# A change to a kernel

A Trainium2 kernel in Tile. Each change is traced through the code before it is run; then its result is given, and at the end why.

## The kernel

This version passes the check below. Parts that the changes do not touch are left out, as marked.

~~~python
from contextlib import ExitStack, contextmanager
from heapq import heappop, heappush
from itertools import chain, islice
import numpy as np
import concourse.bass as bass
import concourse.tile as tile
from concourse import mybir
from concourse._compat import with_exitstack
F32 = mybir.dt.float32
BF16 = mybir.dt.bfloat16
F16 = mybir.dt.float16
F8 = mybir.dt.float8e5
AF = mybir.ActivationFunctionType
ALU = mybir.AluOpType
PSUM = bass.MemoryType.PSUM
DRAM = bass.MemoryType.DRAM
NB, C, HW, L = 4, 96, 64, 4096
T, W = 1024, 512
NT, NW = L // T, L // W
DIN, NS0, RK = 192, 16, 6
NS1, NDIR = 8, 4
HID = 192
NF = 64
NHEAD, HD = 6, 16
FF = 384
EPS = 1e-5
def in_psum(index):
    return index % 3 != 2
def shape_constants():
# ... lines 30 to 59 left out
    out["c_selq"] = np.tile(sel, (2, 1, 1))
# ... lines 61 to 86 left out
    def cols(a):
        return np.asarray(a).reshape(-1, C).T
    def halves(a):
        return np.asarray(a).reshape(-1, 2, C).transpose(2, 0, 1).reshape(C, -1)
# ... lines 91 to 97 left out
    def both(n, f):
        return np.concatenate([f(w[q + n + x]) for x in s], 1)
# ... lines 100 to 114 left out
    def split(a):
        q = a[..., 128:, :]
        return np.stack([a[..., :128, :], np.concatenate([q, q], -2)], -2)
# ... lines 118 to 131 left out
    xq = np.stack([w[q + "xproj_w" + x] for x in s], 0)
# ... lines 133 to 152 left out
class Work:
    def __init__(self, steps, count, due):
        self.steps, self.count, self.due = steps, count, due
        self.taken, self.since, self.done = 0, None, False
    def step(self):
        if not self.done:
            weight = next(self.steps, self)
            self.done = weight is self
            self.taken += 1 if self.done else weight or 1
    def pace(self, now):
        if self.since is None:
            self.since = now
        while not self.done and self.taken * (self.due - self.since) < self.count * (now - self.since + 1):
            self.step()
    def finish(self):
        while not self.done:
            self.step()
class Region:
    def __init__(self, ap):
        self.name = ap.tensor.name
        if ap.space == DRAM:
            pairs, rows = ap.ap, (0, 0)
            at = ap.offset
        else:
            (width, count), pairs = ap.ap[0], ap.ap[1:]
            rows = (ap.offset // width, ap.offset // width + count - 1)
            at = ap.offset % width
        span = [step * (n - 1) for step, n in pairs]
        self.box = rows + (at + sum(s for s in span if s < 0), at + sum(s for s in span if s > 0))
    def meets(self, o):
        a, b = self.box, o.box
        return a[0] <= b[1] and b[0] <= a[1] and a[2] <= b[3] and b[2] <= a[3]
    def covers(self, o):
        a, b = self.box, o.box
        return a[0] <= b[0] and b[1] <= a[1] and a[2] <= b[2] and b[3] <= a[3]
class Op:
    def __init__(self, index, engine):
        self.index, self.engine = index, engine
        self.calls, self.after, self.then, self.holds = [], set(), [], {}
        self.cost, self.land, self.ready, self.left = 0.0, 0.0, 0.0, 0
        self.table = self.form = None
class Engine:
    def __init__(self, plan, name):
        self._plan, self._name = plan, name
    def __getattr__(self, method):
        return lambda *a, **kw: self._plan.add(self._name, method, a, kw)
class Pool:
    def __init__(self, plan, pool, bufs, free):
        self.plan, self.pool, self.bufs, self.free, self.rings = plan, pool, bufs, free, {}
    def tile(self, shape, dtype, tag=None, name=None, bufs=None):
        tag = tag or name
        ring = self.rings.setdefault(tag, [0, []])
        n = ring[0] % (bufs or self.bufs)
        ring[0] += 1
        if n == len(ring[1]):
            ring[1].append(self.pool.tile(list(self.free.get(tag, shape)), dtype, name="%s_%d" % (tag, n)))
        t = ring[1][n]
        if tag in self.free:
            self.plan.open_tile(t, ring[1])
        if list(t.shape) != list(shape):
            n = 1
            for k in shape[1:]:
                n *= k
            t = t[0:shape[0], 0:n]
            if len(shape) == 3:
                t = t.rearrange("p (a b) -> p a b", b=shape[2])
        return t
class Hold:
    def __init__(self, ring):
        self.ring, self.ops, self.left, self.buffer = ring, [], 0, None
class Plan:
    TABLE = {AF.Exp: "exp", AF.Silu: "silu", AF.Softplus: "softplus"}
    SWITCH, TURN, SYNC = 1283.0, 100.0, 100.0
    def __init__(self, nc, least=180.0):
        self.nc, self.ops, self.seen, self.open, self.least = nc, [], {}, None, least
        self.holds = {}
        self.tensor, self.vector, self.scalar = (Engine(self, n) for n in ("tensor", "vector", "scalar"))
        self.gpsimd, self.sync = Engine(self, "gpsimd"), Engine(self, "sync")
    def pool(self, pool, bufs, free={}):
        return Pool(self, pool, bufs, free)
    def open_tile(self, t, ring):
        self.holds[t.tensor.name] = Hold(ring)
    @contextmanager
    def side_by_side(self, overlap=25.0):
        self.open, self.overlap = Op(len(self.ops), "tensor"), overlap
        yield
        op, self.open = self.open, None
        self.ops.append(op)
    def add(self, engine, method, a, kw):
        op = self.open or Op(len(self.ops), engine)
        assert op.engine == engine, (op.engine, engine)
# ... lines 244 to 271 left out
    def touch(self, op, region, write):
        writes, reads = self.seen.setdefault(region.name, ([], []))
        for old, by in writes + reads if write else writes:
            if by is not op and region.meets(old):
                op.after.add(by)
        if write:
            for old in (writes, reads):
                old[:] = [(r, by) for r, by in old if not region.covers(r) or by is op]
        (writes if write else reads).append((region, op))
    @staticmethod
    def columns(ap):
        n = 1
        for _, k in ap.ap[1:]:
            n *= k
        return n
# ... lines 287 to 310 left out
    def order(self):
# ... lines 312 to 331 left out
        while len(out) < len(self.ops):
            at, name = min(
                (clock[n] if can[n] else max(clock[n], wait[n][0][0]), n) for n in names if can[n] or wait[n]
            )
            while wait[name] and wait[name][0][0] <= at:
# ... lines 337 to 381 left out
    def run(self, tc):
        def placed(v, holds):
            hold = holds.get(v.tensor.name) if isinstance(v, bass.AP) else None
            return bass.AP(hold.buffer.tensor, v.offset, v.ap) if hold else v
        with tc.manual_schedule():
            for op in self.order():
                for method, a, kw in op.calls:
                    a = [placed(v, op.holds) for v in a]
                    kw = {n: placed(v, op.holds) for n, v in kw.items()}
                    getattr(getattr(self.nc, op.engine), method)(*a, **kw)
class Common:
    def __init__(self, ctx, tc, w):
        nc = self.nc = tc.nc
        self.tc = tc
        self.w = w
        cp = self.cp = ctx.enter_context(tc.tile_pool(name="common", bufs=1))
        nc.scalar.preload_act_table_set("exp_and_others")
        self.v96 = self.load(cp, "w_v96")
        self.mean_w = self.load(cp, "c_mean")
        self.center_w = self.load(cp, "c_center")
        self.ident = self.load(cp, "c_ident")
        self.mhalf = cp.tile([128, T // 128], F32, name="mhalf")
        nc.vector.memset(self.mhalf, -0.5)
    def load(self, pool, name):
        src = self.w[name]
        t = pool.tile(list(src.shape), F32, name=name)
        self.nc.sync.dma_start(out=t, in_=src)
        return t
    def vec(self, name, i=0):
        at, n = V96[name]
        return self.v96[:, at + i:at + i + 1]
    def vecs(self, name):
        at, n = V96[name]
        return self.v96[:, at:at + n]
    def rsqrt(self, pool, src, eps, name):
        nc = self.nc
        p, n = src.shape
        ve = pool.tile([p, n], F32, tag=name + "_e", name=name + "_e")
        nc.vector.tensor_scalar(ve, src, eps, None, ALU.add)
        rs = pool.tile([p, n], F32, tag=name, name=name)
        nc.gpsimd.tensor_tensor(rs, ve, self.mhalf[:p, 0:n], ALU.pow)
        return rs
    def layer_norm_steps(self, wk, ps, x, out, tag="mm", bufs=1):
# ... lines 425 to 427 left out
        sq = wk.tile([C, width], F32, tag="ln_sq", name="ln_sq", bufs=bufs)
        n = width // 128
        for at in range(0, width, W):
            cs = slice(at, at + W)
            mps = ps.tile([C, W], F32, tag=tag, name="ln_cent")
# ... lines 433 to 436 left out
        vps = ps.tile([128, n], F32, tag=tag, name="ln_var")
# ... lines 438 to 441 left out
        rs = self.rsqrt(wk, vps, EPS, "ln_rs")
        yield
        for at in range(0, width, W):
            cs = slice(at, at + W)
            rps = ps.tile([C, W], F32, tag=tag, name="ln_rstd")
# ... lines 447 to 453 left out
def split_steps(nc, x, parts, ps):
    p, n = x.shape
    for part in parts[0:2]:
        nc.scalar.copy(part, x)
        yield
        off = ps.tile([p, n], F32, tag="mm", name="off_ps")
        nc.scalar.copy(off, part)
        nc.vector.tensor_tensor(x, x, off, ALU.subtract)
        yield
    nc.scalar.copy(parts[2], x)
    yield
class Turn:
    rev = False
    def in_psum(self, index):
        return in_psum(index)
    def begin(self, q, yps):
        return False
class Unit:
    def __init__(self, turn, q, r, j, index, rows):
        self.turn, self.q, self.r, self.j, self.index, self.rows = turn, q, r, j, index, rows
        self.spread = turn.in_psum(index)
        self.first = index == 0
        self.round = []
        self.last = False
class Scan:
    LOOK = 5
    def __init__(self, k, rep, ps, n_state, red, bufs):
        self.k = k
        self.rep, self.ps, self.red, self.bufs = rep, ps, red, bufs
        self.ns, self.dl = n_state, 128 // n_state
        self.per = 32 // self.dl
        self.yps = None
    @property
    def nc(self):
        return self.k.nc
    def spread_states(self, src):
        return bass.AP(src.tensor, src.offset, [(T, self.ns), (0, self.dl), (1, T)])
    def spread_channels(self, src, j):
        at = src.offset + j * self.dl * T
        if self.ns == NS0:
            return bass.AP(src.tensor, at, [(0, self.ns), (T, self.dl), (1, T)])
        return bass.AP(src.tensor, at, [(T, self.dl), (0, self.ns), (1, T)])
    def units(self, turn, parts):
        out = []
        for q, groups in enumerate(parts):
            for r in range(self.per):
                new = []
                for g, rows in groups:
                    new.append(Unit(turn, q, r, g * self.per + r, len(out) + len(new), rows))
                    new[-1].round = new
                out += new
            out[-1].last = True
        return out
    def load(self, u):
        nc = self.nc
        u.d = self.rep.tile([128, T], F32, tag="sc_d", name="sc_d", bufs=self.bufs[0])
        nc.sync.dma_start(out=u.d, in_=self.spread_channels(u.turn.dd, u.j))
        if not u.spread:
            u.u = self.rep.tile([128, T], F32, tag="sc_u", name="sc_u", bufs=self.bufs[1])
            nc.sync.dma_start(out=u.u, in_=self.spread_channels(u.turn.ud, u.j))
    def decay(self, u):
        if not u.spread:
            u.s = self.ps.tile([128, T], F32, tag="s", name="s_ps", bufs=2)
            self.nc.scalar.activation(u.s, u.d, AF.Exp, scale=u.turn.acol(u.j))
        else:
            self.nc.scalar.activation(u.d, u.d, AF.Exp, scale=u.turn.acol(u.j))
    def inputs(self, u):
        u.s = self.ps.tile([128, T], F32, tag="s", name="s_ps", bufs=2)
        with self.nc.side_by_side(overlap=25.0 if self.halves(u) else 0.0):
            for h, (table, du) in enumerate(u.turn.spread(u)):
                self.nc.tensor.matmul(u.s[:, h * W:(h + 1) * W], table, du, start=True, stop=True)
    def halves(self, u):
        return u.turn.spread(u)[0][1].ap[0][1] <= 64
# ... lines 527 to 540 left out
    def outputs(self, u):
        u.c = self.rep.tile([128, T], F32, tag="sc_h", name="sc_h", bufs=self.bufs[2])
        self.nc.gpsimd.tensor_tensor(u.c, u.h, u.turn.bc[:, 1, :], ALU.mult)
    def reduce(self, us):
# ... lines 545 to 547 left out
        if r == 0:
            self.yps = self.ps.tile([128, T], F32, tag="y", name="y_ps", bufs=1)
# ... lines 550 to 564 left out
            def at(n):
                return units[n] if 0 <= n < len(units) else None
# ... lines 567 to 601 left out
def stage_mamba(ctx: ExitStack, k: Common, x: bass.AP, mid: bass.AP, bn: bass.AP):
    nc, tc = k.nc, k.tc
    wp = ctx.enter_context(tc.tile_pool(name="m_w", bufs=1))
    pl = Plan(nc)
    wk = pl.pool(ctx.enter_context(tc.tile_pool(name="m_wk", bufs=1)), 2)
    rep = pl.pool(ctx.enter_context(tc.tile_pool(name="m_rep", bufs=1)), 4)
    dr = pl.pool(ctx.enter_context(tc.tile_pool(name="m_dr", bufs=1, space=DRAM)), 3)
    ps = pl.pool(ctx.enter_context(tc.tile_pool(name="m_ps", bufs=1, space=PSUM)), 2, {"mm": [128, W]})
    NCH, CP = DIN // 8, 128
# ... lines 611 to 621 left out
    def vec(name, i, q):
        at = (("conv_b", "dt_b", "Dp").index(name) * 2 + i) * 2 + q
        return v128[:, at:at + 1]
    conv_w = wp.tile([C + 1, 2, 4, DIN], F32, name="conv_w0")
    z_w = wp.tile([C + 1, 2, DIN], F32, name="z_w0")
    dp_p = wp.tile([CP, 2, CP], F32, name="dp_p")
    dp_q = wp.tile([CP, 2, 64], F32, name="dp_q")
    with tc.tile_pool(name="m_ld", bufs=1) as ld:
        in_w = k.load(ld, "w_in0")
        taps = ld.tile([C + 1, 2, 4, DIN], F32, name="w_conv0")
        for g in (slice(0, C), slice(C, C + 1)):
            nc.sync.dma_start(out=taps[g], in_=k.w["w_conv0"][g])
        gl = ld.tile([C, C + 1], F32, name="gl")
        for i in range(2):
# ... lines 636 to 641 left out
            pw = ps.tile([C + 1, 2 * DIN], F32, tag="mm", name="in_ps")
# ... lines 643 to 646 left out
    stats = wp.tile([C, NB * L // W, 6], F32, name="bn_stats")
    hns = []
    for i in range(2):
        hn = wp.tile([C + 1, T + 3], F32, name="hn%d" % i)
# ... lines 651 to 654 left out
    def load_part(b, t):
        s = wk.tile([C, T], F32, tag="seq", name="seq", bufs=4)
        nc.sync.dma_start(out=s, in_=x[b, :, t * T:(t + 1) * T])
        if t == 0:
            images[b] = [[], wk.tile([C, L // W, 6], F32, tag="gp_st", name="gp_st"), None]
# ... lines 660 to 666 left out
        mv = wk.tile([C, 2], F32, tag="gp_mv", name="gp_mv")
        nc.vector.bn_aggr(mv, st.rearrange("p a b -> p (a b)"))
        yield
        gps = ps.tile([C, 1], F32, tag="mm", name="gp_ps")
        nc.tensor.matmul(gps, gp_w, mv[:, 0:1], start=True, stop=True)
        gp = wk.tile([C, 1], F32, tag="gp", name="gp")
        nc.scalar.activation(gp, gps, AF.Relu, bias=k.vec("gp_b"))
        yield
        gps2 = ps.tile([C, 1], F32, tag="mm", name="gp_ps2")
        nc.tensor.matmul(gps2, fus_w[:, 1, :], gp, start=True, stop=True)
        gterm = wk.tile([C, 1], F32, tag="gterm", name="gterm")
        nc.vector.tensor_tensor(gterm, gps2, k.vec("fus_b"), ALU.add)
        images[b][2] = gterm
    class Tokens(Turn):
        def __init__(self, n, b, i, t):
            self.n, self.b, self.i, self.t = n, b, i, t
            self.ready = Work(self.prepare(), 18, 0)
            self.over = Work(self.after(), 4, 0)
            self.carry = None
        def acol(self, j):
            return acol[:, self.i, j:j + 1]
        def carries(self, j):
            if self.carry is None:
                self.carry = wk.tile([128, NCH], F32, tag="carry", name="carry")
            return (
                0.0 if self.t == 0 else turns[self.n - 1].carry[:, j:j + 1],
                None if self.t == NT - 1 else self.carry[:, j:j + 1],
            )
        def spread(self, u):
            at = sum(in_psum(n) for n in range(16 if u.q else 0, u.index))
            if u.q == 0:
                return [(selp[:, at, :], self.du[:, h, :]) for h in range(2)]
            halves = (slice(0, 64), slice(64, 128))
            return [(selq[g, at, :], self.du[g, 2, :]) for g in halves]
        def project(self, n, weights, source, store):
            for h in range(2):
                pz = ps.tile([CP, W], F32, tag="mm", name="in_ps")
# ... lines 704 to 709 left out
            pz = ps.tile([CP, W], F32, tag="mm", name="in_ps")
# ... lines 711 to 719 left out
        def contract(self, p, wp_, wq, src, store):
            for h in range(2):
                out = ps.tile([p, W], F32, tag="mm", name="out_ps")
                g = slice(64 * h, 64 * h + 64)
                nc.tensor.matmul(out, wp_, src[:, h, :], start=True, stop=False)
                nc.tensor.matmul(out, wq[g, :], src[g, 2, :], start=False, stop=True)
                store(slice(h * W, (h + 1) * W), out)
        def to_dram(self, src, tag):
            out = dr.tile([DIN, T], F32, tag=tag, name=tag)
            nc.sync.dma_start(out=out[0:CP, :].rearrange("c (h w) -> c h w", w=W), in_=src[:, 0:2, :])
            for h in range(2):
                nc.sync.dma_start(out=out[CP:DIN, h * W:(h + 1) * W], in_=src[64 * h:64 * h + 64, 2, :])
            return out
        def prepare(self):
# ... lines 734 to 743 left out
            xc = self.xc = wk.tile([CP, 3, W], F32, tag="xc", name="xc")
            def biased(out, name):
                return lambda m, pz: nc.scalar.activation(
                    out[:, m, :], pz, AF.Identity, bias=vec(name, i, int(m == 2))
                )
# ... lines 749 to 753 left out
            dbl = wk.tile([CP, T], F32, tag="dbl", name="dbl", bufs=1)
# ... lines 755 to 757 left out
            bcd = dr.tile([2 * NS0, T], F32, tag="bcd", name="bcd")
            nc.sync.dma_start(out=bcd, in_=dbl[0:2 * NS0, :])
            yield
            delta = wk.tile([CP, 3, W], F32, tag="delta", name="delta", bufs=1)
# ... lines 762 to 768 left out
            du = self.du = wk.tile([CP, 3, W], F32, tag="du", name="du")
# ... lines 770 to 773 left out
            self.bc = wk.tile([128, 2, T], F32, tag="bc", name="bc")
# ... lines 775 to 780 left out
            sz = self.sz = wk.tile([CP, 3, W], F32, tag="sz", name="sz")
# ... lines 782 to 786 left out
        def begin(self, q, yps):
            for h in range(2):
                if q == 0:
                    out, g, m, table = yps[:, h * W:(h + 1) * W], slice(0, CP), h, dp_p
                else:
                    g = slice(64 * h, 64 * h + 64)
                    out, m, table = yps[g, 0:W], 2, dp_q
                nc.tensor.matmul(
                    out, table[g, self.i, :], self.xc[g, m, :], start=True, stop=False, skip_group_check=True
                )
            return True
        def end(self, q, yps):
            if q == 0:
                sz, y = self.sz[:, 0:2, :], yps.rearrange("p (h w) -> p h w", w=W)
            else:
                sz, y = self.sz[:, 2, :], yps[:, 0:W]
            nc.vector.tensor_tensor(sz, y, sz, ALU.mult)
        def after(self):
# ... lines 805 to 813 left out
            for at in range(0, T, W):
                cs = slice(at, at + W)
                pf = ps.tile([C, W], F32, tag="mm", name="fus_ps")
                nc.tensor.matmul(pf, fus_w[:, 0, :], s[:, cs], start=True, stop=True)
                o = wk.tile([C, W], F32, tag="fused", name="fused")
# ... lines 819 to 833 left out
    def plan(s):
        out = []
        n, at = divmod(s, size)
        if at == size - 3 and 2 <= n + 2 < len(turns):
            turns[n + 2].ready.due = (n + 2) * size - sc.LOOK
            out.append(turns[n + 2].ready)
        if at == 6 and 1 <= n <= len(turns):
            turns[n - 1].over.due = s + 9
            out.append(turns[n - 1].over)
        return out
# ... lines 844 to 847 left out
    mv = wp.tile([C, 2], F32, name="bn_mv")
    nc.vector.bn_aggr(mv, stats.rearrange("p a b -> p (a b)"))
    rs = k.rsqrt(wp, mv[:, 1:2], EPS, "bn_rs")
    nc.vector.tensor_tensor(bn[:, 0:1], rs, k.vec("bn_g"), ALU.mult)
    sm = wp.tile([C, 1], F32, name="bn_sm")
# ... lines 853 to 857 left out
def stage_ss2d(ctx: ExitStack, k: Common, x: bass.AP, mid: bass.AP, bn: bass.AP, mid2: bass.AP):
    nc, tc = k.nc, k.tc
    wp = ctx.enter_context(tc.tile_pool(name="s_w", bufs=1))
    big = ctx.enter_context(tc.tile_pool(name="s_big", bufs=1))
    pl = Plan(nc)
    big = pl.pool(big, 2)
    wk = pl.pool(ctx.enter_context(tc.tile_pool(name="s_wk", bufs=1)), 2)
    rep = pl.pool(ctx.enter_context(tc.tile_pool(name="s_rep", bufs=1)), 4)
    dr = pl.pool(ctx.enter_context(tc.tile_pool(name="s_dr", bufs=1, space=DRAM)), 3)
    ps = pl.pool(ctx.enter_context(tc.tile_pool(name="s_ps", bufs=1, space=PSUM)), 2, {"mm": [128, W]})
    NCH = C // 16
    PW = HW + 2
# ... lines 870 to 878 left out
    selbc = wp.tile([3 * NS1, 128], BF16, name="selbc")
    sel_in = wk.tile([C, W], F32, tag="szt", name="szt", bufs=1)[0:3 * NS1, 0:128]
    nc.sync.dma_start(out=sel_in, in_=k.w["c_selbc"])
    nc.vector.tensor_copy(selbc, sel_in)
    CD = C + 2 * NS1
    wdt = wp.tile([C, 2, NDIR, CD], F32, name="wdt1")
    nc.sync.dma_start(out=wdt[:, :, :, C:CD], in_=k.w["w_bcs1"])
    dt_b = wp.tile([CD, 2 * NDIR], F32, name="dt_b1")
    nc.vector.memset(dt_b, 0.0)
    nc.vector.tensor_copy(dt_b[0:C, :], k.vecs("s_dt_b"))
    dsum = wp.tile([C, 2], F32, name="dsum")
    tables = []
    for tag, name in (("du", "w_xdt1"), ("xt", "w_dt1")):
        tab = wk.tile([C, T], F32, tag=tag, name=tag, bufs=1)[0:RK, 0:2 * NDIR * C]
# ... lines 893 to 895 left out
    for i in range(2):
        for tap in range(9):
            nc.vector.tensor_tensor(conv_w[:, i, tap, :], conv_w[:, i, tap, :], in_w[:, i, 0:C], ALU.mult)
        for d in range(NDIR):
            pw = ps.tile([C, C], F32, tag="mm", name="wdt_ps")
# ... lines 901 to 905 left out
    xp = wp.tile([C, PW, PW], F32, name="xp")
    nc.gpsimd.memset(xp, 0.0)
    x0d = dr.tile([NB, C, L], F32, name="x0d", bufs=1)
    nc = k.nc = pl
    def rows(r, n):
        return xp[:, 1 + r:1 + r + n, 1:1 + HW]
    class Block:
        def __init__(self, b, i):
            self.b, self.i, self.rows = b, i, 0
            self.ready = None
        def first_input(self):
            b = self.b
            x0 = self.xc = big.tile([C, L], F32, tag="xc", name="xc")
            xr = self.ysum = big.tile([C, L], F32, tag="ysum", name="ysum")
            st = wk.tile([C, L // W, 6], F32, tag="gn_st", name="gn_st", bufs=1)
# ... lines 921 to 932 left out
            mv = wk.tile([C, 2], F32, tag="gn_mv", name="gn_mv")
            nc.vector.bn_aggr(mv, st.rearrange("p a b -> p (a b)"))
            gm_ps = ps.tile([C, 1], F32, tag="mm", name="gm_ps")
            nc.tensor.matmul(gm_ps, group, mv[:, 0:1], start=True, stop=True)
            gm = wk.tile([C, 1], F32, tag="gm", name="gm")
            nc.vector.tensor_copy(gm, gm_ps)
            dm = wk.tile([C, 1], F32, tag="dm", name="dm")
            nc.vector.tensor_tensor(dm, mv[:, 0:1], gm, ALU.subtract)
            gq = wk.tile([C, 1], F32, tag="gq", name="gq")
            nc.vector.scalar_tensor_tensor(gq, dm, dm, mv[:, 1:2], ALU.mult, ALU.add)
            yield
            gv_ps = ps.tile([C, 1], F32, tag="mm", name="gv_ps")
# ... lines 945 to 947 left out
            shift = wk.tile([C, 1], F32, tag="gn_sh", name="gn_sh")
# ... lines 949 to 955 left out
        def prepare(self):
            i = self.i
            if i == 0:
                yield from self.first_input()
            else:
                self.xc = big.tile([C, L], F32, tag="xc", name="xc")
                self.ysum = big.tile([C, L], F32, tag="ysum", name="ysum")
            first = self is blocks[0]
            yield from self.convolve(0, HW // 4 if first else HW)
            yield from self.gates()
            if first:
                yield from self.convolve(HW // 4, HW)
        def convolve(self, r0, r1):
            i, xc = self.i, self.xc
            run = HW // 4 if self is blocks[0] else HW // 2
            for r in range(r0, r1, 8):
                pa = ps.tile([C, W], F32, tag="mm", name="xc_ps")
# ... lines 973 to 983 left out
        def gates(self):
            i, ysum = self.i, self.ysum
            self.szd = dr.tile([C, L], F32, tag="szd", name="szd")
            for r in range(0, HW, 8):
                pz = ps.tile([C, W], F32, tag="mm", name="z_ps")
                nc.tensor.matmul(pz, in_w[:, i, C:2 * C], rows(r, 8), start=True, stop=True)
                nc.scalar.copy(ysum[:, r * HW:(r + 8) * HW], pz)
                yield
                if r % 32 == 24:
                    cs = slice((r - 24) * HW, (r + 8) * HW)
                    nc.scalar.activation(ysum[:, cs], ysum[:, cs], AF.Silu)
                    nc.sync.dma_start(out=self.szd[:, cs], in_=ysum[:, cs])
        def finish(self):
            b, i = self.b, self.i
            for t in range(L // W):
                cs = slice(t * W, (t + 1) * W)
                ys = self.ysum[:, cs]
                sz = wk.tile([C, W], F32, tag="szt", name="szt", bufs=1)
# ... lines 1002 to 1006 left out
                if i == 1:
                    x0 = wk.tile([C, W], F32, tag="x0", name="x0")
                    nc.sync.dma_start(out=x0, in_=x0d[b, :, cs])
                yield
                po = ps.tile([C, W], F32, tag="mm", name="out_ps")
# ... lines 1012 to 1017 left out
    class Tokens(Turn):
        def __init__(self, block, n, d, t, step):
            self.block, self.n, self.d, self.t, self.step = block, n, d, t, step
            self.rev = d >= 2
            self.ready = Work(self.prepare(), 2, 0)
            self.mixed = Work(self.mix(), 4, 0)
            self.narrowed = Work(self.narrow(), 6, 0)
            self.carry = None
        def acol(self, j):
            return acol[:, self.block.i, self.d, j:j + 1]
        def spread(self, u):
            return [(sel[:, u.j, :], self.du[:, h * W:(h + 1) * W]) for h in range(2)]
        def carries(self, j):
            if self.carry is None:
                self.carry = wk.tile([128, NCH], F32, tag="carry", name="carry")
            return (
                0.0 if self.step == 0 else turns[self.n - 1].carry[:, j:j + 1],
                None if self.step == NT - 1 else self.carry[:, j:j + 1],
            )
        def tokens(self):
            at = self.t * T
            if self.d % 2 == 0:
                return self.block.xc[:, at:at + T]
            xt = wk.tile([C, T], F32, tag="xt", name="xt", bufs=1)
            view = self.block.xc.rearrange("p (h w) -> p w h", w=HW)[:, at // HW:(at + T) // HW, :]
            nc.scalar.copy(xt.rearrange("p (w h) -> p w h", h=HW), view)
            return xt
        def prepare(self):
# ... lines 1046 to 1050 left out
            delta = wk.tile([CD, T], F32, tag="delta", name="delta", bufs=1)
            for at in range(0, T, W):
                pd = ps.tile([CD, W], F32, tag="mm", name="dt_ps")
# ... lines 1054 to 1057 left out
            dd = dr.tile([CD, T], F32, tag="dd", name="dd", bufs=2 + 2)
            nc.sync.dma_start(out=dd, in_=delta)
            yield
            du = wk.tile([C, T], F32, tag="du", name="du", bufs=2)
            nc.gpsimd.tensor_tensor(du, delta[0:C, :], xt, ALU.mult)
            ud = dr.tile([C, T], F32, tag="ud", name="ud", bufs=2 + 1)
            nc.sync.dma_start(out=ud[64:C, :], in_=du[64:C, :])
            self.dd, self.du, self.ud = dd, du, ud
        def narrow(self):
            x = wk.tile([64, 128], F32, tag="bc_in", name="bc_in", bufs=1)
# ... lines 1068 to 1071 left out
            parts = [wk.tile([64, 128], BF16, tag="bc_part%d" % n, name="bc_part", bufs=1) for n in range(3)]
            yield from split_steps(nc, x, parts, ps)
            sd = dr.tile([3, NS1, T], BF16, tag="bcd", name="bcd", bufs=3)
            for n, p in enumerate(parts):
                nc.sync.dma_start(out=bass.AP(sd.tensor, sd[n].offset, part), in_=p)
            self.stack = wk.tile([3 * NS1, T], BF16, tag="bc_stack", name="bc_stack", bufs=2)
            nc.sync.dma_start(out=self.stack, in_=sd.rearrange("n r t -> (n r) t"))
        def mix(self):
            self.bc = wk.tile([128, 2, T], F32, tag="bc", name="bc")
            src = self.dd[C:C + NS1, :]
            nc.sync.dma_start(
                out=self.bc[:, 0, :], in_=bass.AP(src.tensor, src.offset, [(0, 16), (T, NS1), (1, T)])
            )
            yield
            for at in range(0, T, W):
                pb = ps.tile([128, W], F32, tag="mm", name="bc_ps")
                nc.tensor.matmul(pb, selbc, self.stack[:, at:at + W], start=True, stop=True)
                nc.scalar.copy(self.bc[:, 1, at:at + W], pb)
                yield
        def end(self, q, yps):
# ... lines 1092 to 1098 left out
            elif self.d % 2 == 0:
                nc.vector.tensor_tensor(ysum[:, cs], ysum[:, cs], yps, ALU.add)
            else:
                n_w = T // HW
                view = ysum.rearrange("p (h w) -> p w h", w=HW)[:, n_w * t:n_w * (t + 1), :]
                nc.vector.tensor_tensor(view, view, yps.rearrange("p (w h) -> p w h", h=HW), ALU.add)
    blocks = [Block(b, i) for pair in ((0, 1), (2, 3)) for i in range(2) for b in pair]
    turns = []
# ... lines 1107 to 1114 left out
    for n in range(len(blocks)):
        steps, count = [], 0
        if n > 0:
            steps.append(blocks[n - 1].finish())
            count += 33
        if n + 1 < len(blocks):
            steps.append(blocks[n + 1].prepare())
            count += 9 + 8 * 4 + 22 * (1 - blocks[n + 1].i)
        between.append(Work(chain(*steps), count, (n + 1) * slot - 2 - 6 * 2))
        if n + 1 < len(blocks):
            blocks[n + 1].ready = between[-1]
# ... lines 1126 to 1153 left out
def stage_tokens(ctx: ExitStack, k: Common, mid2: bass.AP, out: bass.AP):
    tc = k.tc
    pl = Plan(k.nc, least=180.0)
    wp = ctx.enter_context(tc.tile_pool(name="t_w", bufs=1))
    big = pl.pool(ctx.enter_context(tc.tile_pool(name="t_big", bufs=1)), 1)
    wk = pl.pool(ctx.enter_context(tc.tile_pool(name="t_wk", bufs=1)), 2)
    dr = pl.pool(ctx.enter_context(tc.tile_pool(name="t_dr", bufs=1, space=DRAM)), 4)
    ps = pl.pool(
        ctx.enter_context(tc.tile_pool(name="t_ps", bufs=1, space=PSUM)), 7, {"mm": [128, W]}
    )
    nc = k.nc = pl
    def load_image(b):
        t = big.tile([C, L], F32, tag="t", name="t", bufs=2)
        for r in range(4):
            nc.sync.dma_start(out=t[:, r * 1024:(r + 1) * 1024], in_=mid2[b, :, r * 1024:(r + 1) * 1024])
        return t
    xls = []
    for n in range(2):
        xl = wp.tile([C + 1, L], F32, name="xl%d" % n)
        nc.gpsimd.memset(xl[C:C + 1, :], 1.0)
        xls.append(xl)
    def norm(x, out, load=False, near=False):
        if load or not near:
            rows = wk.tile([C, W], F32, tag="ln_rows", name="ln_rows", bufs=3)
        if load:
            nc.sync.dma_start(out=rows, in_=x)
            x = rows
        cent = ps.tile([C, W], F32, tag="mm", name="ln_cent")
        nc.tensor.matmul(cent, k.center_w, x, start=True, stop=True)
        sq = wk.tile([C, W], F32, tag="ln_sq", name="ln_sq", bufs=2)
        nc.scalar.activation(sq, cent, AF.Square)
        if near:
            var = ps.tile([128, 4], F32, tag="mm", name="ln_var")
            with nc.side_by_side(overlap=240.0):
                for q in range(4):
                    nc.tensor.matmul(
                        var[:, q:q + 1], sq[:, q * 128:(q + 1) * 128], k.mean_w, start=True, stop=True
                    )
            rs = k.rsqrt(wk, var, EPS, "ln_rs")
            nc.scalar.copy(sq, cent)
            cent, rows = sq, ps.tile([C, W], F32, tag="mm", name="ln_rstd")
            with nc.side_by_side(overlap=300.0):
                for q in range(4):
                    nc.tensor.matmul(
                        rows[:, q * 128:(q + 1) * 128], rs[:, q:q + 1].to_broadcast([128, C]), k.ident,
                        start=True, stop=True,
                    )
        else:
            var = ps.tile([1, W], F32, tag="mm", name="ln_var")
            nc.tensor.matmul(var, k.mean_w, sq, start=True, stop=True)
            row = sq[0:1, :]
            nc.vector.tensor_scalar(row, var, EPS, None, ALU.add)
            ve = wk.tile([128, 4], F32, tag="ln_rs_e", name="ln_rs_e")
            nc.sync.dma_start(out=ve, in_=row.rearrange("o (t q) -> o t q", q=4))
            rs = wk.tile([128, 4], F32, tag="ln_rs", name="ln_rs")
            nc.gpsimd.tensor_tensor(rs, ve, k.mhalf[:, 0:4], ALU.pow)
            rd = dr.tile([1, W], F32, tag="ln_rd", name="ln_rd")
            nc.sync.dma_start(out=rd.rearrange("o (t q) -> (o t) q", q=4), in_=rs)
            nc.sync.dma_start(out=rows, in_=bass.AP(rd.tensor, rd.offset, [(0, C), (1, W)]))
        if out.dtype == F8:
            nc.vector.tensor_tensor(out, cent, rows, ALU.mult, saturate=False)
        else:
            nc.vector.tensor_tensor(out, cent, rows, ALU.mult)
    def norms(b, xl):
        for r in range(NW):
            cs = slice(r * W, (r + 1) * W)
            norm(mid2[b, :, cs], xl[0:C, cs], load=True, near=b == 0)
            yield 2
    for _ in norms(0, xls[0]):
        pass
    given = big.tile([128, NF, C], F32, tag="fa", name="fa", bufs=2).rearrange("p k c -> p (k c)")
# ... lines 1225 to 1238 left out
    NH = NF // 2 + 1
    twid = wp.tile([128, NH, 128], F32, name="c_twid")
    late = wp.tile([128, NF - NH, 64], F32, name="c_twid_late")
    for k0 in range(0, NH, 11):
        nc.sync.dma_start(out=twid[:, k0:k0 + 11, :], in_=k.w["c_twid"][:, k0:k0 + 11, :])
    nc.sync.dma_start(out=late, in_=k.w["c_twid"][:, NH:NF, 0:64])
    s1 = k.rsqrt(wp, k.vecs("v1"), EPS, "bn1_rs")
    nc.vector.tensor_tensor(s1, s1, k.vecs("g1"), ALU.mult)
    sm = wp.tile([C, 2], F32, name="bn1_sm")
    nc.vector.tensor_tensor(sm, k.vecs("m1"), s1, ALU.mult)
    nc.vector.tensor_tensor(w1n[:, :, C], k.vecs("be1"), sm, ALU.subtract)
    w1t = wp.tile([C + 1, HID], F32, name="w1t")
    for q in range(2):
        nc.vector.tensor_scalar(w1n[:, q, 0:C], w1n[:, q, 0:C], s1[:, q:q + 1], None, ALU.mult)
        pt = ps.tile([C + 1, C], F32, tag="mm", name="w1_ps")
        nc.tensor.matmul(pt, w1n[:, q, :], k.ident[:C, :C], start=True, stop=True)
        nc.vector.tensor_copy(w1t[:, q * C:(q + 1) * C], pt)
    s2 = k.rsqrt(wp, k.vec("v2"), EPS, "bn2_rs")
    nc.vector.tensor_tensor(s2, s2, k.vec("g2"), ALU.mult)
    b2 = wp.tile([C, 1], F32, name="bn2_b")
    nc.vector.tensor_tensor(b2, k.vec("m2"), s2, ALU.mult)
    nc.vector.tensor_tensor(b2, k.vec("be2"), b2, ALU.subtract)
    nid = wp.tile([C, 2], F32, name="nid")
    nc.vector.tensor_scalar(nid, k.vecs("id"), -1.0, None, ALU.mult)
    nrd = wp.tile([C, 2], F32, name="nrd")
    nc.vector.tensor_scalar(nrd, k.vecs("rd"), -1.0, None, ALU.mult)
    f1 = wp.tile([C, 2, FF], F8, name="f1")
    f2 = wp.tile([128, 2, 3, C], F8, name="f2")
    fb1 = wp.tile([128, 2, 3], F32, name="fb1")
    fb2 = wp.tile([C, 2], F32, name="fb2")
    for i in range(2):
        nc.scalar.activation(f1[:, i, :], f1_in[:, i, :], AF.Copy, saturate=False)
        nc.scalar.activation(f2[:, i, :, :], f2_in[:, i, :, :], AF.Copy, saturate=False)
    fb1q = wp.tile([128, 2, 3], F8, name="fb1q")
    nc.vector.tensor_copy(fb1q, fb1_in, saturate=False)
    nc.vector.tensor_copy(fb1, fb1q)
    fb2q = wp.tile([C, 2], F8, name="fb2q")
    for i, n in enumerate(("fb2a", "fb2b")):
        nc.vector.tensor_copy(fb2q[:, i:i + 1], k.vec(n), saturate=False)
    nc.vector.tensor_copy(fb2, fb2q)
    def spectral(t, xl, ahead):
        xv = xl.rearrange("p (a n) -> p n a", n=NF)
        h = big.tile([128, C, NF], F32, tag="hz", name="h")
        for g in range(NF // 4):
            ph = ps.tile([128, 4, C], F32, tag="mm", name="h_ps")
            with nc.side_by_side(overlap=176.0):
                for j in range(4):
                    for q in range(2):
# ... lines 1287 to 1292 left out
        fa = [big.tile([128, NF, C], F32, tag="fa", name="fa", bufs=2)[:, 0:NH, :] for q in range(2)]
        for g in range(C // 12):
            pf = [ps.tile([128, 12, NH], F32, tag="mm", name="fa_ps") for q in range(2)]
# ... lines 1296 to 1307 left out
        zw = big.tile([128, C, NF], F32, tag="hz", name="zw")
        nc.gpsimd.memset(zw[:, :, NH:NF], 0.0)
        for k0 in range(0, NH, 4):
# ... lines 1311 to 1313 left out
            for q in range(2):
                px = ps.tile([C, nj, 128], F32, tag="mm", name="x_ps")
                with nc.side_by_side(overlap=240.0):
                    for j in range(nj):
                        nc.tensor.matmul(px[:, j, :], fa[q][:, k0 + j, :], twid[:, k0 + j, :], start=True, stop=True)
                u = wk.tile([C, W], F32, tag="u", name="u").rearrange("p (j r) -> p j r", j=4)[:, 0:nj, :]
                re, im = px[:, :, 0:64], px[:, :, 64:128]
                nc.scalar.activation(
                    u[:, :, 0:64], im, AF.Identity, scale=nid[:, q:q + 1], bias=k.vec("rb", q)
                )
                nc.scalar.activation(
                    u[:, :, 64:128], re, AF.Identity, scale=k.vec("id", q), bias=k.vec("ib", q)
                )
                z = wk.tile([C, 4, 128], F32, tag="z%d" % q, name="z")[:, 0:nj, :]
                nc.vector.scalar_tensor_tensor(z, px, k.vec("rd", q), u, ALU.mult, ALU.add)
                if nj == 4:
                    m = wk.tile([C, 4, 128], F32, tag="zm", name="zm")[:, lo:nj, :]
                    mr, mi = m[:, :, 0:64], m[:, :, 64:128]
                    nc.scalar.activation(
                        mr, im[:, lo:nj, :], AF.Identity, scale=k.vec("id", q), bias=k.vec("rb", q)
                    )
                    nc.vector.scalar_tensor_tensor(
                        mr, re[:, lo:nj, :], k.vec("rd", q), mr, ALU.mult, ALU.add
                    )
                    nc.vector.scalar_tensor_tensor(
                        mi, im[:, lo:nj, :], nrd[:, q:q + 1], u[:, lo:nj, 64:128], ALU.mult, ALU.add
                    )
                nc.vector.tensor_scalar(z, z, 0.0, None, ALU.max)
                if nj == 4:
                    nc.vector.tensor_scalar(m, m, 0.0, None, ALU.max)
                    zr, zi = z[:, lo:nj, 0:64], z[:, lo:nj, 64:128]
                    nc.gpsimd.tensor_tensor(zr, zr, mr, ALU.add)
                    nc.gpsimd.tensor_tensor(zi, zi, mi, ALU.subtract)
                zs.append(z)
            yield 2
            pw = ps.tile([128, nj, C], F32, tag="mm", name="zw_ps")
            with nc.side_by_side(overlap=220.0):
                for j in range(nj):
                    for q in range(2):
                        nc.tensor.matmul(pw[:, j, :], zs[q][:, j, :], w2[:, q, :], start=q == 0, stop=q == 1)
            nc.scalar.copy(zw.rearrange("p c n -> p n c")[:, k0:k0 + nj, :], pw)
            yield 1
            if k0 % 8:
                yield from islice(ahead, 1)
        bz = big.tile([128, NF, C], F32, tag="fa", name="bz", bufs=2)
        for g in range(C // 8):
            po = ps.tile([128, 8, NF], F32, tag="mm", name="bz_ps")
            with nc.side_by_side(overlap=65.0):
                for j in range(8):
                    for ri in range(2):
# ... lines 1364 to 1368 left out
            if g % 2:
                nc.scalar.copy(at, po)
            else:
                nc.vector.tensor_copy(at, po)
# ... lines 1373 to 1376 left out
        for g in range(NF // 8):
            po = ps.tile([C, 8, NF], F32, tag="mm", name="o_ps")
            with nc.side_by_side(overlap=220.0):
                for j in range(8):
                    n = g * 8 + j
                    table = twid[:, n, 0:64] if n < NH else late[:, n - NH, :]
                    nc.tensor.matmul(po[:, j, :], bz[:, n, :], table, start=True, stop=True)
            o = wk.tile([C, W], F32, tag="u", name="o").rearrange("p (j n) -> p j n", j=8)
            nc.scalar.activation(o, po, AF.Identity, scale=s2, bias=b2)
            view = tv[:, g * 8:(g + 1) * 8, :]
            nc.vector.tensor_tensor(view, view, o, ALU.add)
            yield 2
    def ffn(t, i, dst, near):
        for r in range(NW):
            cs = slice(r * W, (r + 1) * W)
            xq = wk.tile([C, W], F8, tag="xq", name="xq")
            norm(t[:, cs], xq, near=near)
            yield 2
            hq = wk.tile([128, 3, W], F8, tag="hq", name="hq")
            for j in range(3):
                pf = ps.tile([128, W], F32, tag="mm", name="f1_ps")
                nc.tensor.matmul(pf, f1[:, i, j * 128:(j + 1) * 128], xq, start=True, stop=True)
                y = wk.tile([128, W], F16, tag="fy", name="fy")
                nc.scalar.copy(y, pf)
                nc.vector.tensor_scalar(y, y, fb1[:, i, j:j + 1], 0.0, ALU.add, ALU.max)
                nc.gpsimd.tensor_copy(hq[:, j, :], y, saturate=False)
            yield 1
            po = ps.tile([C, W], F32, tag="mm", name="f2_ps")
            with nc.side_by_side(overlap=0.0):
                for j in range(3):
                    nc.tensor.matmul(po, f2[:, i, j, :], hq[:, j, :], start=j == 0, stop=j == 2)
            o = wk.tile([C, W], F16, tag="fy", name="fo")
            nc.scalar.copy(o, po)
            nc.vector.tensor_scalar(o, o, fb2[:, i:i + 1], None, ALU.add)
            nc.gpsimd.tensor_tensor(t[:, cs], t[:, cs], o, ALU.add)
            if dst is not None:
                nc.sync.dma_start(out=dst[:, cs], in_=t[:, cs])
            yield 1
    def attention(t, xl, near):
        psv = ps.tile([C, C], F32, tag="vk", name="vk_ps", bufs=1)
        for r in range(NW):
            cs = slice(r * W, (r + 1) * W)
            norm(t[:, cs], xl[0:C, cs], near=near)
            yield 2
            for g in range(2):
                pk = ps.tile([128, 2, 2 * C], F32, tag="mm", name="kv_ps")
                with nc.side_by_side(overlap=0.0):
                    for j in range(2):
                        at = r * W + (g * 2 + j) * 128
                        nc.tensor.matmul(pk[:, j, :], xl[:, at:at + 128], w_kv, start=True, stop=True)
                kv = wk.tile([128, 2, 2 * C], F32, tag="kv", name="kv")
                if g:
                    nc.scalar.copy(kv, pk)
                else:
                    nc.vector.tensor_copy(kv, pk)
                with nc.side_by_side(overlap=0.0):
                    for j in range(2):
                        n = (r * 2 + g) * 2 + j
                        nc.tensor.matmul(
                            psv, kv[:, j, C:2 * C], kv[:, j, 0:C], start=n == 0, stop=n == L // 128 - 1
                        )
            yield 1
        vk = wk.tile([C, C], F32, tag="vk", name="vk", bufs=1)
        nc.vector.tensor_tensor(vk, psv, heads, ALU.mult)
        pm = ps.tile([C, C], F32, tag="mm", name="m_ps")
        nc.tensor.matmul(pm, vk, w_ff, start=True, stop=True)
        m = wk.tile([C, C], F32, tag="m", name="m", bufs=1)
        nc.vector.tensor_copy(m, pm)
        pq = ps.tile([C + 1, C], F32, tag="mm", name="qm_ps")
        nc.tensor.matmul(pq, w_q, m, start=True, stop=True)
        qm = wk.tile([C + 1, C], F32, tag="qm", name="qm", bufs=1)
        nc.vector.tensor_copy(qm, pq)
        yield 1
        for r in range(NW):
            cs = slice(r * W, (r + 1) * W)
            po = ps.tile([C, W], F32, tag="mm", name="at_ps")
            nc.tensor.matmul(po, qm, xl[:, cs], start=True, stop=True)
            nc.vector.scalar_tensor_tensor(t[:, cs], po, k.vec("bff"), t[:, cs], ALU.add, ALU.add)
            yield 1
    ts = []
    spectral_steps = NF // 4 + C // 12 + 3 * 9 + C // 8 + 2 * NF // 8
    rest_steps = 2 * 4 * NW + 3 * NW + 1 + NW
    for b in range(NB + 1):
        streams = []
        if b < NB:
            ts.append(load_image(b))
            ahead, count = iter(()), spectral_steps
            if b + 1 < NB:
                ahead, count = norms(b + 1, xls[0]), spectral_steps + 2 * NW
            streams.append((spectral(ts[b], xls[0], ahead), count))
        if b > 0:
            t = ts[b - 1]
            near = b == NB
            steps = chain(ffn(t, 0, None, near), attention(t, xls[1], near), ffn(t, 1, out[b - 1], near))
            streams.append((steps, rest_steps))
        done = [0] * len(streams)
        live = list(range(len(streams)))
        while live:
            n = min(live, key=lambda n: done[n] / streams[n][1])
            weight = next(streams[n][0], 0)
            done[n] += weight
            if not weight:
                live.remove(n)
    pl.run(tc)
    k.nc = pl.nc
@with_exitstack
def kernel_body(ctx: ExitStack, tc: tile.TileContext, x: bass.AP, w: dict, out: bass.AP):
    k = Common(ctx, tc, w)
    dp = ctx.enter_context(tc.tile_pool(name="mids", bufs=1, space=DRAM))
    mid = dp.tile([NB, C, L], F32, name="mid")
    mid2 = dp.tile([NB, C, L], F32, name="mid2")
    bn = k.cp.tile([C, 2], F32, name="bn_scale")
    stage_mamba(k, x, mid, bn)
    stage_ss2d(k, x, mid, bn, mid2)
    stage_tokens(k, mid2, out)
def kernel(**inputs):
    import concourse.bacc as _bacc
    from concourse.bass_utils import run_bass_kernel_spmd as _run
    nc = _bacc.Bacc("TRN2", target_bir_lowering=False, num_devices=1)
    given = {n: np.asarray(a) for n, a in inputs.items()}
    arrays = {"x": np.ascontiguousarray(given.pop("x")).reshape(NB, C, L)}
    arrays.update(arrange(given))
    arrays.update(shape_constants())
    arrays = {f"in_{n}_dram": a for n, a in arrays.items()}
    aps = {
        n[3:-5]: nc.dram_tensor(n, a.shape, mybir.dt.from_np(a.dtype), kind="ExternalInput").ap()
        for n, a in arrays.items()
    }
    out = nc.dram_tensor("out_0_dram", (NB, C, L), F32, kind="ExternalOutput").ap()
    with tile.TileContext(nc) as tc:
        kernel_body(tc, aps.pop("x"), aps, out)
    r = _run(nc, [arrays], core_ids=[0])
    return r.results[0]["out_0_dram"].reshape(NB, C, HW, HW)
~~~

## The check

Each version is built for the chip and then run in the instruction-level simulator with its race detector on. The run must end, and the outputs must be finite and agree with the reference within bounds. A version can fail by a data race, a semaphore race, a deadlock, NaN or inf, wrong values, a read of memory that it has not written, or a refusal by the build. The simulator fills memory that was never written with NaN and refuses most reads of bytes that still belong to an earlier tile. Tile gives a tile its slot at its first write; tiles of one tag take their slots in the order in which the code first writes them, while other ready work may be reordered; a deadlock over slots is found when the kernel is built.

## Change 1, to the kernel above

~~~diff
--- before.py
+++ after.py
@@ -1172,52 +1172,30 @@
         xl = wp.tile([C + 1, L], F32, name="xl%d" % n)
         nc.gpsimd.memset(xl[C:C + 1, :], 1.0)
         xls.append(xl)
-    def norm(x, out, load=False, near=False):
-        if load or not near:
-            rows = wk.tile([C, W], F32, tag="ln_rows", name="ln_rows", bufs=3)
+    mean = wp.tile([C, C], F32, name="mean")
+    nc.vector.memset(mean, 1.0 / C)
+    eps = wp.tile([C, 1], F32, name="eps")
+    nc.vector.memset(eps, EPS)
+    def norm(x, out, load=False):
         if load:
+            rows = wk.tile([C, W], F32, tag="ln_rows", name="ln_rows")
             nc.sync.dma_start(out=rows, in_=x)
             x = rows
         cent = ps.tile([C, W], F32, tag="mm", name="ln_cent")
         nc.tensor.matmul(cent, k.center_w, x, start=True, stop=True)
-        sq = wk.tile([C, W], F32, tag="ln_sq", name="ln_sq", bufs=2)
+        sq = wk.tile([C, W], F32, tag="ln_sq", name="ln_sq")
         nc.scalar.activation(sq, cent, AF.Square)
-        if near:
-            var = ps.tile([128, 4], F32, tag="mm", name="ln_var")
-            with nc.side_by_side(overlap=240.0):
-                for q in range(4):
-                    nc.tensor.matmul(
-                        var[:, q:q + 1], sq[:, q * 128:(q + 1) * 128], k.mean_w, start=True, stop=True
-                    )
-            rs = k.rsqrt(wk, var, EPS, "ln_rs")
-            nc.scalar.copy(sq, cent)
-            cent, rows = sq, ps.tile([C, W], F32, tag="mm", name="ln_rstd")
-            with nc.side_by_side(overlap=300.0):
-                for q in range(4):
-                    nc.tensor.matmul(
-                        rows[:, q * 128:(q + 1) * 128], rs[:, q:q + 1].to_broadcast([128, C]), k.ident,
-                        start=True, stop=True,
-                    )
+        var = ps.tile([C, W], F32, tag="mm", name="ln_var")
+        nc.tensor.matmul(var, mean, sq, start=True, stop=True)
+        nc.scalar.activation(sq, var, AF.Sqrt, bias=eps)
+        if out.dtype == F8:
+            nc.vector.tensor_tensor(out, cent, sq, ALU.mult, saturate=False)
         else:
-            var = ps.tile([1, W], F32, tag="mm", name="ln_var")
-            nc.tensor.matmul(var, k.mean_w, sq, start=True, stop=True)
-            row = sq[0:1, :]
-            nc.vector.tensor_scalar(row, var, EPS, None, ALU.add)
-            ve = wk.tile([128, 4], F32, tag="ln_rs_e", name="ln_rs_e")
-            nc.sync.dma_start(out=ve, in_=row.rearrange("o (t q) -> o t q", q=4))
-            rs = wk.tile([128, 4], F32, tag="ln_rs", name="ln_rs")
-            nc.gpsimd.tensor_tensor(rs, ve, k.mhalf[:, 0:4], ALU.pow)
-            rd = dr.tile([1, W], F32, tag="ln_rd", name="ln_rd")
-            nc.sync.dma_start(out=rd.rearrange("o (t q) -> (o t) q", q=4), in_=rs)
-            nc.sync.dma_start(out=rows, in_=bass.AP(rd.tensor, rd.offset, [(0, C), (1, W)]))
-        if out.dtype == F8:
-            nc.vector.tensor_tensor(out, cent, rows, ALU.mult, saturate=False)
-        else:
-            nc.vector.tensor_tensor(out, cent, rows, ALU.mult)
+            nc.vector.tensor_tensor(out, cent, sq, ALU.mult)
     def norms(b, xl):
         for r in range(NW):
             cs = slice(r * W, (r + 1) * W)
-            norm(mid2[b, :, cs], xl[0:C, cs], load=True, near=b == 0)
+            norm(mid2[b, :, cs], xl[0:C, cs], load=True)
             yield 2
     for _ in norms(0, xls[0]):
         pass
@@ -1386,11 +1364,11 @@
             view = tv[:, g * 8:(g + 1) * 8, :]
             nc.vector.tensor_tensor(view, view, o, ALU.add)
             yield 2
-    def ffn(t, i, dst, near):
+    def ffn(t, i, dst):
         for r in range(NW):
             cs = slice(r * W, (r + 1) * W)
             xq = wk.tile([C, W], F8, tag="xq", name="xq")
-            norm(t[:, cs], xq, near=near)
+            norm(t[:, cs], xq)
             yield 2
             hq = wk.tile([128, 3, W], F8, tag="hq", name="hq")
             for j in range(3):
@@ -1412,11 +1390,11 @@
             if dst is not None:
                 nc.sync.dma_start(out=dst[:, cs], in_=t[:, cs])
             yield 1
-    def attention(t, xl, near):
+    def attention(t, xl):
         psv = ps.tile([C, C], F32, tag="vk", name="vk_ps", bufs=1)
         for r in range(NW):
             cs = slice(r * W, (r + 1) * W)
-            norm(t[:, cs], xl[0:C, cs], near=near)
+            norm(t[:, cs], xl[0:C, cs])
             yield 2
             for g in range(2):
                 pk = ps.tile([128, 2, 2 * C], F32, tag="mm", name="kv_ps")
@@ -1466,8 +1444,7 @@
             streams.append((spectral(ts[b], xls[0], ahead), count))
         if b > 0:
             t = ts[b - 1]
-            near = b == NB
-            steps = chain(ffn(t, 0, None, near), attention(t, xls[1], near), ffn(t, 1, out[b - 1], near))
+            steps = chain(ffn(t, 0, None), attention(t, xls[1]), ffn(t, 1, out[b - 1]))
             streams.append((steps, rest_steps))
         done = [0] * len(streams)
         live = list(range(len(streams)))
~~~

### Trace

1. The diff, hunk by hunk.
- Setup: two tiles are added to `wp`, `mean` [96, 96] F32 and `eps` [96, 1] F32, each filled by `nc.vector.memset`.
- `norm`: the parameter `near` goes. `rows` exists only under `load` and takes the default of 2 slots instead of 3. `ln_sq` stays at 2 slots by default.
- `norm`, middle: both variance branches go, with the tags `ln_rs_e`, `ln_rs`, `ln_rd`, one `[1, W]` PSUM tile, one `[128, 4]` PSUM tile and the `ln_rstd` tile. A single `[C, W]` tile `var` of tag "mm" replaces them, with one matmul and one `AF.Sqrt`.
- `norm`, end: the two final products read `sq` instead of `rows`.
- `norms`, `ffn`, `attention` and the main loop: the argument `near` is dropped.

2. Callers. `norm(mid2[b, :, cs], xl[0:C, cs], load=True)`, `norm(t[:, cs], xq)` and `norm(t[:, cs], xl[0:C, cs])` fit `norm(x, out, load=False)`. The chain calls `ffn(t, 0, None)`, `attention(t, xls[1])` and `ffn(t, 1, out[b - 1])`, which fit their new signatures. No printed line still names `near`. This closes.

3. Are `mean` and `eps` written before use? `nc = k.nc = pl` stands above them, so both memsets are recorded ops, ahead of the first `norm` in program order. `touch` adds the writer to `op.after` for a later read that meets the region, provided `add` registers the bias operand. The body of `add` is left out. Other activations pass `bias=k.vec("rb", q)` or a planned tile such as `bias=b2`, so tile biases already travel this path. The tiles cover all 96 rows and all columns read. No unwritten byte is visible.

4. Shapes of the first trip, b=0, r=0. `rows` is [96, 512], loaded from `mid2[0, :, 0:512]`. `cent` = `center_w`.T @ rows, [96, 512] F32, 2048 bytes per partition, exactly one bank. `sq` = Square(cent), [96, 512] in SBUF. `var` = `mean`.T @ `sq`: contraction 96, output 96 rows, 512 columns, one bank. Every entry of `mean` is 1/96, so each of the 96 output rows holds the mean of cent² over the channels of its token. That is the variance, already replicated over partitions, so no broadcast is needed. A middle trip, r=4, has columns 2048:2560, and the last, r=7, has 3584:4096. The arithmetic is the same each time.

5. PSUM banks. The "mm" ring has 7 slots of [128, 512] F32 and "vk" has 1, in total 8 banks, as before. In `norm`, `cent` and `var` are live together: 2 slots. The old near branch allocated three. Reuse of an mm slot needs its earlier readers finished; how `order` hands out buffers is left out. The hold of `var` ends at the Sqrt, and that of `cent` at the final product. `var` waits on no tile requested later in the same `norm`, and `cent` only on `sq` and `var`; with 7 slots in the ring, no slot cycle shows.

6. In-place reuse of `sq`. The matmul reads `sq`, then `nc.scalar.activation(sq, var, AF.Sqrt, bias=eps)` overwrites it. Can the overwrite pass the matmul's read? The activation reads `var`, which that matmul writes, so the read-after-write edge orders it, and `touch` also records write-after-read against the matmul. This closes.

7. Engine legality. The ScalarE Sqrt reads PSUM and writes SBUF in F32. VectorE `tensor_tensor(out, cent, sq, ...)` has one PSUM input and one SBUF input, which satisfies the limit of one PSUM tensor input stated in the Trainium skill's "PSUM — Partial Sum Buffer". The output is SBUF F32 or F8. GpSimd no longer takes part in `norm`, and no DMA remains besides the load. All start at partition 0.

8. The table for Sqrt. `Plan.TABLE` names Exp, Silu and Softplus only, and `exp_and_others` is preloaded. The Trainium skill's "ScalarE: Activation LUTs" places sqrt in a separate set and says that a function missing from the active set gives wrong smooth values with no fault, but that a compiler back-end pass normally puts the load in. Whether `cost` or `order` handles a function outside `TABLE` is in left-out lines, so no finding is drawn. Sqrt's approximation error is far too small to decide anything by itself.

9. Space. `mean` adds 384 bytes and `eps` a few per partition; `ln_rows` drops one slot of 2048 bytes. Growth is negative. The `dr` pool is now without tiles in the printed lines; pools allocate through `tile`, so nothing is reserved by it.

10. What does the final product compute? The old far branch had `nc.gpsimd.tensor_tensor(rs, ve, k.mhalf[:, 0:4], ALU.pow)`, with `mhalf` filled with -0.5. So `rows` held (var+eps)^(-0.5), and `cent * rows` was the layer norm. The near branch took the same power through `k.rsqrt`. The new line gives `sq` = sqrt(1·var + eps), by the formula `func(scale * in + bias)`. That is the standard deviation and not its reciprocal.

11. Is there an inversion anywhere later? The following lines are `nc.vector.tensor_tensor(out, cent, sq, ALU.mult, saturate=False)` and `nc.vector.tensor_tensor(out, cent, sq, ALU.mult)`. Neither is `ALU.divide`, and no reciprocal stands between. With var = 4, the right factor is 0.5 and the one used is 2, off by a factor of 4. With var = 0.25, the right factor is 2 and the one used is 0.5. In general the ratio is var + eps, which is 1 only for tokens with unit variance.

12. Does it reach the output? `norms(0, xls[0])` feeds `spectral`, whose result is added to `tv` through `s2` and `b2`. The same `norm` feeds both `ffn` calls and the attention, and `ffn(t, 1, out[b - 1])` stores `t`. Every image passes four wrong norms. The residual carries part of the right value, but the added branches are scaled wrongly token by token.

13. Could it become non-finite first? `sq` is finite, since var ≥ 0 and eps is positive. The F8 output is written with `saturate=False`; `float8e5` tops out at tens of thousands, which needs a very large deviation in `t`. The attention is cubic in the normalized scale, so growth is conceivable, but weights and `heads` scaling are not printed. Overflow is possible, not shown.

14. Weighing. Ordering, banks, space and operand rules close in the printed lines. The missing inversion in steps 10 and 11 holds on every schedule and touches every output. The forecast is finite but wrong values, with overflow to inf as a lesser alternative.

Verdict before the run: it gives wrong values (chance of passing: 3 in 100).

### Result

The version produced NaN or inf.

~~~text
NonfiniteError: xq_0_23783 has 1925 nonfinite elements, 3.9164225260416665%
~~~

## Trying a fix

Steps 10 and 11 found the fault: `norm` multiplies by the standard deviation. Step 13's overflow followed: 1925 of the 96 × 512 elements of `xq_0`, 3.916 percent, likely left `float8e5`'s range under `saturate=False`. Both final products need division by `sq`.

~~~diff
--- before.py
+++ after.py
@@ -1190,7 +1190,7 @@
         nc.scalar.activation(sq, var, AF.Sqrt, bias=eps)
         if out.dtype == F8:
-            nc.vector.tensor_tensor(out, cent, sq, ALU.mult, saturate=False)
+            nc.vector.tensor_tensor(out, cent, sq, ALU.divide, saturate=False)
         else:
-            nc.vector.tensor_tensor(out, cent, sq, ALU.mult)
+            nc.vector.tensor_tensor(out, cent, sq, ALU.divide)
     def norms(b, xl):
         for r in range(NW):
~~~

Dividing `cent` by sqrt(var + eps) restores the layer norm for every caller, and normalized values over 96 channels stay below 10, far inside `float8e5`. The divisor is positive because of eps. Tiles, operands and dependencies stay as they were. The remaining risks are a refusal of `ALU.divide` on VectorE, and the error of the Sqrt table moving F8 roundings; both look small beside the bounds. Chance of passing: 84 in 100.

The patched version was refused by the build.

~~~text
DOES NOT COMPILE: (TensorTensor: I-23859)Source Kernel "kernel:"File "kernel.py",line 391 [INTERNAL_ERROR] [NCC_IXCG966] Instruction engine check failed (DVE)
 6# 0x000055F0F187C59B in bin/walrus_driver
[cut]
~~~

### A second try, on top of the first

The cause of the first try stands, but its patch fell short: the build refused it before anything ran. The message names a TensorTensor, I-23859, failing the engine check for DVE, that is VectorE. Line 391 is the `getattr` dispatch in `Plan.run`, through which every recorded call is issued, so it does not single out a caller. The only instructions the patch altered are the two `nc.vector.tensor_tensor` calls that took `ALU.divide`; with `ALU.mult` they built, so the operator is what was refused. The rest of the message is a cut stack. The inversion must therefore come from an operation VectorE has: `reciprocal`, which the Trainium skill's "ScalarE: Activation LUTs" recommends for this engine. One in-place call after Sqrt serves both products, which return to `ALU.mult`.

~~~diff
--- before.py
+++ after.py
@@ -1189,8 +1189,9 @@
         nc.tensor.matmul(var, mean, sq, start=True, stop=True)
         nc.scalar.activation(sq, var, AF.Sqrt, bias=eps)
+        nc.vector.reciprocal(sq, sq)
         if out.dtype == F8:
-            nc.vector.tensor_tensor(out, cent, sq, ALU.divide, saturate=False)
+            nc.vector.tensor_tensor(out, cent, sq, ALU.mult, saturate=False)
         else:
-            nc.vector.tensor_tensor(out, cent, sq, ALU.divide)
+            nc.vector.tensor_tensor(out, cent, sq, ALU.mult)
     def norms(b, xl):
         for r in range(NW):
~~~

`sq` becomes 1 / sqrt(var + eps), so both products give the layer norm again, with operators that already built. The recorded write of `sq` orders the reciprocal between Sqrt and product, and no tile or slot is added. The main risk is whether the left-out part of `Plan.add` and its cost model take `reciprocal`; the error of Sqrt before F8 rounding is a smaller one. Chance of passing: 85 in 100.

The patched version passed the check.

The pass confirms that the inverse was the missing piece. The patched version was not run on a chip. The patch cures the fault and keeps the whole change, at the price of one more VectorE instruction in each `norm`. The second cause's "must therefore come from an operation VectorE has" is too strong: the kernel above inverted on GpSimd with `ALU.pow`. That the nonfinite elements came from the range of `float8e5` is likely and no more, since no run tested it alone.

## Why change 1 failed

The deciding rule is the formula that step 10 quotes: the engine returns a root, and no line of the change inverted it. A true layer norm over 96 channels is bounded by about the square root of 96. Before the change, `ALU.pow` with -0.5 kept the same `saturate=False` product within that bound. A chip would compute the same wrong scale.

The trace in hindsight. Steps 10 and 11 found the fault; step 14 ranked the outcomes wrongly when it forecast finite values and made overflow the lesser alternative. That ranking rested on step 13, which said that overflow "needs a very large deviation in `t`" and closed on "possible, not shown", without following the size of `t`.

By step 10's formula, `xq` holds the normalized value times the variance. At three deviations, a variance near 20000, that is a deviation near 140, already reaches the tens of thousands that step 13 named. The printed code offers ways to grow: `spectral` adds a branch whose input is no longer normalized, and `attention` sums `kv` products over all 4096 tokens before multiplying by `xl` again. The sizes of inputs and weights are not printed, and which `ffn` call failed is not shown. Still, the narrow unsaturated tile would meet such values before the outputs are compared.

Step 11 named `ALU.divide` and a reciprocal side by side as inversions. The build refused the first in VectorE's `tensor_tensor`; the patched version uses the second.

To carry over. When a change to a normalization loses its inverse, follow the magnitude of the result into the narrowest dtype that receives it; with `saturate=False` into `float8e5`, an unbounded product can turn non-finite before any value comparison is made.
